# A change to a kernel

A Trainium2 kernel in Tile. Each change is traced through the code before it is run; then its result is given, and at the end why.

## The inputs

From the reference program:

~~~python
kernel_name = 'mk_seq_postln_d2_jaxref_r8_99f123'
~~~

The reference program's inputs, by name, type and shape:

~~~text
L0_attn_x: float32 [8, 256, 128]
L0_attn_W_dkv: float32 [128, 32]
L0_attn_W_uk: float32 [32, 512]
L0_attn_W_uv: float32 [32, 512]
L0_attn_W_dq: float32 [128, 64]
L0_attn_W_uq: float32 [64, 512]
L0_attn_W_qr: float32 [64, 256]
L0_attn_W_kr: float32 [128, 32]
L0_attn_W_out: float32 [512, 128]
L0_attn_idx_wq: float32 [128, 256]
L0_attn_idx_wk: float32 [128, 64]
L0_attn_idx_w: float32 [4]
L0_attn_raw_delta: float32 [16]
L0_ffn_Wr: float32 [128, 8]
L0_ffn_br: float32 [8]
L0_ffn_W1: float32 [8, 128, 512]
L0_ffn_W2: float32 [8, 512, 128]
L1_attn_A: float32 [128, 16, 16]
L1_attn_Bp: float32 [128, 16]
L1_attn_Cp: float32 [128, 16]
L1_attn_Dp: float32 [128]
L1_attn_Wg: float32 [128, 128]
L1_attn_bg: float32 [128]
L1_attn_gamma: float32 [128]
L1_attn_beta: float32 [128]
L1_ffn_enc_W: float32 [128, 256]
L1_ffn_enc_b: float32 [256]
L1_ffn_s2c_W: float32 [256, 64]
L1_ffn_s2c_b: float32 [64]
L1_ffn_rW1: float32 [64, 64]
L1_ffn_rb1: float32 [64]
L1_ffn_rW2: float32 [64, 8]
L1_ffn_rb2: float32 [8]
L1_ffn_We1: float32 [8, 64, 128]
L1_ffn_be1: float32 [8, 128]
L1_ffn_We2: float32 [8, 128, 64]
L1_ffn_be2: float32 [8, 64]
L1_ffn_c2s_W: float32 [64, 256]
L1_ffn_c2s_b: float32 [256]
L1_ffn_dec_W: float32 [256, 128]
L1_ffn_dec_b: float32 [128]
L1_ffn_ln_g: float32 [128]
L1_ffn_ln_b: float32 [128]
~~~

## The kernel

This version passes the check below. Parts that the changes do not touch are left out, as marked.

~~~python
import math
from contextlib import ExitStack
from itertools import chain
import numpy as np
import concourse.bass as bass
import concourse.tile as tile
from concourse import mybir
from concourse._compat import with_exitstack
F32 = mybir.dt.float32
U32 = mybir.dt.uint32
I32 = mybir.dt.int32
U8 = mybir.dt.uint8
AF = mybir.ActivationFunctionType
ALU = mybir.AluOpType
AX = mybir.AxisListType
PSUM = bass.MemoryType.PSUM
DRAM = bass.MemoryType.DRAM
P = 128
B, L, D = 8, 256, 128
NT = B * L // P
CKV, CQ, NH, DH, DR = 32, 64, 8, 64, 32
HALF = DR // 2
NIH = 4
KTS, LW = 96, 64
KPAST = KTS - LW
TB0 = 32
WIN = LW + TB0
KEYS = WIN + KPAST
NWIN = (L - LW) // TB0
NEG = -1.0e30
GONE = -3.0e38
UNSEEN = -2.0e38
E0, FFN0 = 8, 512
NS = 16
H1, M1, E1 = 256, 64, 8
HE1 = H1 // 2
EPS = 1e-5
SCALE = (DH + DR) ** -0.5
TB1 = 64
NK = L // TB1
NIOTA = 24
LN_EXP = "natural_log_exp_and_others"
GELU = "gelu_and_others"
SIGMOID = "sigmoid_and_others"
GROUPS = ((0, 6), (6, 2))
KW = TB1 - 1 + L
DCH = 4
SOON = 48
UNITS = 3
HALVES = ((0, 0), (0, 1), (1, 0), (2, 0), (1, 1), (2, 1))
HK = 8 * KPAST
def shape_constants():
    ident = np.eye(P, dtype=np.float32)
    rev = np.ascontiguousarray(ident[::-1])
    def no(ok, out=NEG):
        return np.where(ok, 0.0, out).astype(np.float32)
# ... lines 57 to 65 left out
    first = np.tile(np.arange(8, 0, -1, dtype=np.float32), (P, 1))
    count = np.tile(np.arange(NIOTA, dtype=np.float32), (P, 1))
# ... lines 68 to 79 left out
    before = np.triu(np.ones((P, P), np.float32), 1)
    return {"c_eye": np.concatenate([ident, rev, before, np.ones((P, P), np.float32), *own_rows], 1).astype(np.float32), "c_masks": masks, "c_angles": angles, "c_angles_g": angles_g}
@with_exitstack
def tile_two_layers(ctx: ExitStack, tc: tile.TileContext, a: dict, out: bass.AP):
    nc = tc.nc
    const = ctx.enter_context(tc.tile_pool(name="const", bufs=1))
    big = ctx.enter_context(tc.tile_pool(name="big", bufs=1))
    dram = ctx.enter_context(tc.tile_pool(name="dram", bufs=1, space=DRAM))
    banks = ctx.enter_context(ExitStack())
    psum = banks.enter_context(tc.tile_pool(name="psum", bufs=2, space=PSUM))
    def ps(tag, name):
        return psum.tile([P, 512], F32, tag=tag, name=name, bufs={"e": 1, "x": 3}.get(tag))
    def cload(name, shape, src, eng=None, slow=False, pool=const):
        t = pool.tile(shape, F32, tag=name, name=name)
        if slow:
            with nc.allow_non_contiguous_dma(reason="small parameter"):
                (eng or nc.sync).dma_start(out=t, in_=src)
        else:
            (eng or nc.sync).dma_start(out=t, in_=src)
        return t
    def row(name, src, n, pool=const):
        return cload(name, [1, n], src.rearrange("(o n) -> o n", o=1), pool=pool)
    def column(name, src, n, pool=const):
        return cload(name, [n, 1], src.rearrange("(n o) -> n o", o=1), slow=True, pool=pool)
    def spread(name, src, n, pool=const):
        return cload(name, [P, n], src.partition_broadcast(P), pool=pool)
    lw = ctx.enter_context(tc.tile_pool(name="lw", bufs=1))
    work = ctx.enter_context(tc.tile_pool(name="work", bufs=2))
    during = ctx.enter_context(ExitStack())
    att = during.enter_context(tc.tile_pool(name="att", bufs=2))
    asking = ctx.enter_context(ExitStack())
    ask = asking.enter_context(tc.tile_pool(name="ask", bufs=2))
    prepared = ctx.enter_context(ExitStack())
    prep = prepared.enter_context(tc.tile_pool(name="prep", bufs=1, side="right"))
# ... lines 114 to 118 left out
    dl = prep.tile([P, HALF + 1], F32, name="dl")
# ... lines 120 to 126 left out
    x = big.tile([P, NT, D], F32, name="x")
    nc.sync.dma_start(out=x[:, 0:2, :], in_=x_src[:, 0:2, :])
    eye = const.tile([P, 4 * P], F32, name="eye")
    ident, rev, before, every = (eye[:, u * P : (u + 1) * P] for u in range(4))
    eyes = att.tile([P, 4, P], F32, name="eyes", bufs=1)
# ... lines 132 to 135 left out
    masks = const.tile([P, edges[5]], F32, name="masks")
    m_ia, m_ib, first8, count, own = (masks[:, u:v] for u, v in zip(edges[:5], edges[1:6]))
    allowed = [att.tile([P, 8 * KEYS], F32, name=f"allowed{f}", bufs=1) for f in range(2)]
    nc.sync.dma_start(out=masks, in_=a["c_masks"][:, : edges[5]])
    ang = prep.tile([P, 2, 4, HALF], F32, name="ang")
# ... lines 141 to 143 left out
    wki = const.tile([P, 2 * DH], F32, name="wki")
    nc.scalar.dma_start(out=wki[:, 0:DH], in_=a["L0_attn_idx_wk"])
    nc.scalar.dma_start(out=wki[:, DH : 2 * DH], in_=a["L0_attn_idx_wk"])
    wkv = const.tile([P, 64], F32, name="wkv")
    nc.scalar.dma_start(out=wkv[:, 0:32], in_=a["L0_attn_W_kr"])
    nc.scalar.dma_start(out=wkv[:, 32:64], in_=a["L0_attn_W_dkv"])
    wuq = prep.tile([CQ, NH * DH], F32, name="wuq")
    nc.scalar.dma_start(out=wuq, in_=a["L0_attn_W_uq"])
    wuk = prep.tile([CKV, NH * DH], F32, name="wuk")
    nc.scalar.dma_start(out=wuk, in_=a["L0_attn_W_uk"])
    wdq = cload("wdq", [P, CQ], a["L0_attn_W_dq"])
    wq_all = const.tile([CQ, 512], F32, name="wq_all")
    nc.sync.dma_start(out=wq_all[:, 0:256], in_=a["L0_attn_W_qr"])
    ag = prep.tile([P, UNITS, 2, 2, HK], F32, name="ag")
# ... lines 158 to 165 left out
    eps = const.tile([P, 1], F32, name="eps")
    nc.vector.memset(eps, EPS)
    ones = const.tile([1, P], F32, name="ones")
    nc.vector.memset(ones, 1.0)
    minus_half = const.tile([P, NT], F32, name="minus_half")
    nc.vector.memset(minus_half, -0.5)
    zero = const.tile([P, D], F32, name="zero")
    nc.vector.memset(zero, 0.0)
    half_pi = prep.tile([P, 1], F32, name="half_pi")
    nc.vector.memset(half_pi, math.pi / 2)
    xgr = big.tile([P, TB1, NK, B], F32, name="xgr")
    tables = [dram.tile([L, CKV], F32, tag=f"table{b}", name=f"table{b}") for b in range(B)]
    lists = [dram.tile([192, KPAST], U8, tag=f"list{b}", name=f"list{b}") for b in range(B)]
    kpad = dram.tile([D, KW], F32, tag="kpad", name="kpad")
    onehot = const.tile([P, NT, E0], F32, name="onehot")
    best_prob = const.tile([P, NT], F32, name="best_prob")
    place = const.tile([P, NT], F32, name="place")
    places = const.tile([P, NT], U32, name="places")
    sorted_in = [dram.tile([(2 * n * E0 + E0 - 1) * P, D], F32, tag=f"in{b}", name=f"sorted_in{b}") for b, n in GROUPS]
    sorted_out = [dram.tile([(2 * n + E0 - 1) * P, D], F32, tag=f"out{b}", name=f"sorted_out{b}") for b, n in GROUPS]
    bases = []
    for k, (_, nb) in enumerate(GROUPS):
        bases.append(const.tile([P, E0], F32, name=f"base{k}"))
    qbds = [att.tile([P, 2, 4, NH, TB0], F32, tag=f"qbd{f}", name=f"qbd{f}", bufs=1) for f in range(2)]
    qws = [att.tile([2 * DR, 4, NH, TB0], F32, tag=f"qw{f}", name=f"qw{f}", bufs=1) for f in range(2)]
# ... lines 191 to 194 left out
    sg = prep.tile([P, HALF + 1], F32, name="sg")
    nc.vector.reciprocal(sg, dl)
    sh, ch, sd, cd = (prep.tile([P, HALF + 1], F32, name=name) for name in ("sh", "ch", "sd", "cd"))
# ... lines 198 to 200 left out
    cs = const.tile([P, 4, 4, HALF], F32, name="cs")
    cg = ask.tile([P, UNITS, 2, 2, HK], F32, name="cg", bufs=1)
    wql = wq_all[:, 256:512].rearrange("p (q r c) -> p q r c", q=NH // 2, r=2)
    wuvo = const.tile([P, 2, D], F32, name="wuvo")
    wgT = const.tile([P, D], F32, name="wgT")
    wr = lw.tile([P, E0], F32, name="wr")
    br = lw.tile([P, E0], F32, name="br")
    bg = lw.tile([P, D], F32, name="bg")
    def heads_on_partitions(w, n, name):
        t = prep.tile([P, NH // 2, n], F32, name=name)
        pt = ps("x", name + "_ps")
        for q in range(NH // 2):
            nc.tensor.transpose(pt[:, q * n : (q + 1) * n], w[:, q * P : (q + 1) * P], ident[:n, :n])
        yield
        nc.vector.tensor_copy(t.rearrange("p q n -> p (q n)"), pt[:, : NH // 2 * n])
        return t
    angled, clear = set(), set()
    def angles_of_gathered(u):
        cdp, sdp = cd[:, HALF:], sd[:, HALF:]
        for v in range(2):
            tg = prep.tile([P, 2, HK], F32, tag="tg", name=f"tg{u}_{v}", bufs=2)
            nc.vector.tensor_scalar_mul(tg, ag[:, u, :, 1 - v, :], sdp)
            nc.vector.scalar_tensor_tensor(
                cg[:, u, :, v, :], ag[:, u, :, v, :], cdp, tg, ALU.mult, ALU.add if v else ALU.subtract
            )
            yield
        angled.add(u)
    def preparation():
# ... lines 229 to 231 left out
        u1, u2, v1, v2 = (prep.tile([P, 4, HALF], F32, name=name) for name in ("u1", "u2", "v1", "v2"))
# ... lines 233 to 255 left out
    def further_preparation():
        nc.sync.dma_start(out=eye[:, P : 4 * P], in_=a["c_eye"][:, P : 4 * P])
        wuv = prep.tile([CKV, NH * DH], F32, name="wuv")
        nc.sync.dma_start(out=wuv, in_=a["L0_attn_W_uv"])
        wout = prep.tile([P, NH // 2, D], F32, name="wout")
        nc.sync.dma_start(out=wout, in_=a["L0_attn_W_out"].rearrange("(q p) e -> p q e", p=P))
        nc.sync.dma_start(out=x[:, 4:NT, :], in_=x_src[:, 4:NT, :])
        wg = prep.tile([P, D], F32, name="wg")
# ... lines 264 to 289 left out
        for k, (_, nb) in enumerate(GROUPS):
# ... lines 291 to 293 left out
    def cleared():
        for k, t in enumerate(sorted_in):
            n = t.shape[0] // P
            tv = t.rearrange("(p n) d -> p n d", p=P)
            for n0 in range(0, n, 4):
                m = min(4, n - n0)
                nc.sync.dma_start(out=tv[:, n0 : n0 + m, :], in_=zero.unsqueeze(1).to_broadcast([P, m, D]))
                yield
            clear.add(k)
    def transposed(src, name):
        n = src.shape[1]
        pt = ps("t", name + "_ps")
        for f in range(n):
            nc.tensor.transpose(pt[:, f * P : (f + 1) * P], src[:, f, :], ident)
        t = work.tile([P, 4 * P] if n > 2 else [P, 2 * P], F32, tag=f"xT{n}", name=name, bufs=4)
        nc.scalar.copy(t[:, : n * P], pt[:, : n * P])
        return t
    def transposed_steps(src, name, tag="x", copy=None):
        n = src.shape[1]
        pt = ps(tag, name + "_ps")
        for f in range(n):
            nc.tensor.transpose(pt[:, f * P : (f + 1) * P], src[:, f, :], ident)
        yield
        t = work.tile([P, 2 * P], F32, tag=f"xT{n}", name=name, bufs=4)
        (copy or nc.scalar.copy)(t[:, : n * P], pt[:, : n * P])
        yield
        return t
    def finish(steps):
        for _ in steps:
            pass
    def moments(src, n, tag):
        st = work.tile([P, n, 6], F32, tag=tag + "_st", name=tag + "_st")
        mv = work.tile([P, n, 2], F32, tag=tag + "_mv", name=tag + "_mv")
        for f in range(n):
            nc.vector.bn_stats(st[:, f, :], src[:, f, :])
        for f in range(n):
            nc.vector.bn_aggr(mv[:, f, :], st[:, f, :])
        return mv
    def normalised(dst, src, n, tag, on_pool=False):
        mv = moments(src, n, tag)
        rs = work.tile([P, n], F32, tag=tag + "_rs", name=tag + "_rs")
        if on_pool:
            ve = work.tile([P, n], F32, tag=tag + "_ve", name=tag + "_ve")
            nc.vector.tensor_scalar_add(ve, mv[:, :, 1], EPS)
            nc.gpsimd.tensor_tensor(rs, ve, minus_half[:, :n], ALU.pow)
        else:
            nc.scalar.activation(rs, mv[:, :, 1], AF.Ln, bias=eps)
            nc.scalar.activation(rs, rs, AF.Exp, scale=-0.5)
        for f in range(n):
            nc.vector.tensor_scalar(dst[:, f, :], src[:, f, :], mv[:, f, 0:1], rs[:, f : f + 1], ALU.subtract, ALU.mult)
    def normalised_steps(dst, src, n, tag):
        mv = moments(src, n, tag)
        yield
        rs = work.tile([P, n], F32, tag=tag + "_rs", name=tag + "_rs")
        nc.scalar.activation(rs, mv[:, :, 1], AF.Ln, bias=eps)
        nc.scalar.activation(rs, rs, AF.Exp, scale=-0.5)
        yield
        for f in range(n):
            nc.vector.tensor_scalar(dst[:, f, :], src[:, f, :], mv[:, f, 0:1], rs[:, f : f + 1], ALU.subtract, ALU.mult)
        yield
    def rotated(dst, src, tmp, table, n):
        nc.vector.tensor_mul(tmp[..., 0:HALF], src[..., HALF:DR], table[2])
        nc.vector.tensor_mul(tmp[..., HALF:DR], src[..., 0:HALF], table[3])
        yield
        nc.vector.tensor_mul(dst, src, table[0])
        yield
        nc.vector.tensor_add(dst, dst, tmp)
    def angle_table(at, shape):
        n = len(at)
        whole = cs[:, at[0] : at[0] + n].rearrange("p v u i -> p v (u i)")
        def over(t):
            return t.unsqueeze(2).to_broadcast(shape + [t.shape[-1]])
        return {
            0: over(whole[:, :, 0:DR]),
            2: over(whole[:, :, DR : DR + HALF]),
            3: over(whole[:, :, DR + HALF : 2 * DR]),
        }
    def picked(b, st):
        xb = x[:, 2 * b : 2 * b + 2, :]
# ... lines 373 to 382 left out
        qiT = ask.tile([P, 2, L], F32, tag="qiT", name=f"qiT_{b}", bufs=1)
        nc.scalar.copy(qiT.rearrange("p c t -> p (c t)"), pq)
        kiT = ask.tile([P, L], F32, tag="kiT", name=f"kiT_{b}", bufs=1)
        nc.scalar.copy(kiT, pk[:, :L])
        tab = att.tile([P, 2, 4, DR], F32, tag="tab", name=f"tab_{b}", bufs=3)
# ... lines 388 to 390 left out
        ak = ask.tile([P, 2, DR], F32, tag="ak", name=f"ak_{b}")
# ... lines 392 to 402 left out
        win = att.tile([WIN, NWIN, CKV], F32, tag="win", name=f"win_{b}", bufs=3)
# ... lines 404 to 406 left out
        def best(t0, n, m, f):
# ... lines 408 to 417 left out
            sc = ask.tile([P, 2, 2, 192], F32, tag="isc", name=f"isc_{b}_{t0}", bufs=1)
# ... lines 419 to 423 left out
            cur = ask.tile([P, 192], F32, tag="cur0", name=f"cur_{b}_{t0}")
# ... lines 425 to 430 left out
            top = ask.tile([P, KPAST], F32, tag="top", name=f"top_{b}_{t0}")
            idx = ask.tile([P, KPAST], U32, tag="idx", name=f"idx_{b}_{t0}")
            for r in range(KPAST // 8):
# ... lines 434 to 436 left out
                if r + 1 < KPAST // 8:
                    nxt = ask.tile([P, 192], F32, tag=f"cur{(r + 1) % 2}", name=f"cur_{b}_{t0}_{r}")
# ... lines 439 to 441 left out
            idxs = ask.tile([P, KPAST], U8, tag="idxs", name=f"idxs_{b}_{t0}")
# ... lines 443 to 446 left out
            for u in range((t0 - 64) // 64, (t0 - 64 + n) // 64):
                m = KTS if u == 0 else P
                ib = ask.tile([P, 16, 4 * KPAST], U8, tag=f"idxb{u}", name=f"idxb_{b}_{u}", bufs=1)
# ... lines 450 to 460 left out
    def gathered(b, st, halves):
        tab = st["tab"]
        def chosen(u, h):
            hot = []
            for k in range(2 if u == 2 else 1):
                m = (KTS if u == 0 else P, 64)[k]
                t = ask.tile([P, 2, 4, 4 * KPAST], F32, tag="hot", name=f"hot_{b}_{u}_{h}_{k}", bufs=3)
# ... lines 468 to 475 left out
        def rows_of(pt, c, hot):
            for k, m, t in hot:
                for i in range(4):
                    nc.tensor.matmul(
                        pt[DR * i : DR * (i + 1), :], tab[:m, k, c, :], t[:m, :, i, :],
                        start=k == 0, stop=k == len(hot) - 1,
                    )
        def turned(u, h, pm):
            t1 = ask.tile([P, 2, HK], F32, tag="gtmp", name=f"gtmp_{b}_{u}_{h}")
            nc.vector.tensor_mul(t1.rearrange("p v k -> p (v k)"), pm, cg[:, u, h].rearrange("p v k -> p (v k)"))
            return t1
        def complete(u, h, t1, pl):
            kg = att.tile([P, 2, 8, KPAST], F32, tag="kg", name=f"kg_{b}_{u}_{h}", bufs=7)
            kgf = kg.rearrange("p k q r -> p k (q r)")
            rows = att.tile([P, 8, CKV], F32, tag="rows", name=f"rows_{b}_{u}_{h}", bufs=7)
            nc.scalar.copy(kgf[:, 1], pl[:, :HK])
            nc.vector.transpose(out=rows.rearrange("p q c -> p (q c)"), in_=pl[:, :HK])
            nc.gpsimd.tensor_tensor(kgf[:, 0], t1[:, 0], t1[:, 1], ALU.add)
            gathers.append((st, u, h))
            st["kg", u, h] = kg, rows
# ... lines 496 to 517 left out
    def asked(b, st):
        xT, tab = st["xT"], st["tab"]
        tmk = ask.tile([P, 2, 1, DR], F32, tag="tmk", name=f"tmk_{b}")
# ... lines 521 to 524 left out
        cqT = ask.tile([CQ, 2, 4, TB0], F32, tag="cqT", name=f"cqT_{b}", bufs=1)
        nc.vector.tensor_copy(cqT, pc[:CQ, :L].rearrange("p (f q a) -> p f a q", f=2, a=4))
        yield
        kst = att.tile([2 * DR, L], F32, tag="kst", name=f"kst_{b}")
# ... lines 529 to 536 left out
        qd = att.tile([P, 2, 2, NH, TB0], F32, tag="qd", name=f"qd_{b}", bufs=1)
        ab = ask.tile([P, 2, NH, DR], F32, tag="rtmp", name=f"ab_{b}", bufs=1)
        mu = ask.tile([P, 2, NH, DR], F32, tag="mu", name=f"mu_{b}", bufs=1)
# ... lines 540 to 554 left out
        tmp = ask.tile([P, 2, NH, DR], F32, tag="rtmp", name=f"rtmp_{b}", bufs=1)
        qr = ask.tile([P, 2, NH, DR], F32, tag="qr", name=f"qr_{b}", bufs=1)
# ... lines 557 to 564 left out
    def as_weights(st, f):
        for i in range(4):
            rows = slice(TB0 * i, TB0 * (i + 1))
            nc.sync.dma_start(out=qbds[f][rows, :, i], in_=st["qd"][rows, f])
            for k in range(2):
                nc.sync.dma_start(out=qws[f][DR * k : DR * (k + 1), i], in_=st["qd"][rows, f, k])
    def placed(st, f):
        for i in range(4):
            copy = nc.scalar.copy if i < 2 else nc.vector.tensor_copy
            rows = slice(TB0 * i, TB0 * (i + 1))
            for k in range(2):
                copy(qws[f][DR * k : DR * (k + 1), i], st["qd"][rows, f, k])
            copy(qbds[f][rows, :, i], st["qd"][rows, f])
    class Group:
        def __init__(self, b, f, g, st):
            self.b, self.f, self.g, self.st = b, f, g, st
            self.name = f"{b}_{f}_{g}"
            self.fours = [self.four(j) for j in range(4)]
        def four(self, j):
            f, g, st = self.f, self.g, self.st
            kg, rows = st["kg", j // 2 + 1 if f else 0, g // 4]
            i = 4 * (j % 2) + g % 4
            return max(0, 4 * f + j - 2), kg[:, :, i, :], rows[:, i, :]
        def scores(self):
            f, g, st = self.f, self.g, self.st
            s = ps("s", f"s_{self.name}")
            for j, (w, _, _) in enumerate(self.fours):
                nc.tensor.matmul(
# ... lines 593 to 603 left out
            self.sm = att.tile([P, KEYS], F32, tag="sm", name=f"sm_{self.name}")
            self.stat = att.tile([P, 4], F32, tag="stat", name=f"stat_{self.name}", bufs=4)
# ... lines 606 to 609 left out
        def exponentials(self):
            nc.scalar.activation(
                self.sm, self.sm, AF.Exp, bias=self.stat[:, 0:1], scale=-1.0, accum_out=self.stat[:, 1:2]
            )
        def weights(self):
            nc.vector.reciprocal(self.stat[:, 2:3], self.stat[:, 1:2])
            self.en = att.tile([P, KEYS], F32, tag="en", name=f"en_{self.name}", bufs=3)
            nc.scalar.activation(self.en, self.sm, AF.Copy, scale=self.stat[:, 2:3])
        def turned(self):
            pe = ps("e", f"pe_{self.name}")
            for k in range(2):
                for i in range(4):
                    rows = slice(TB0 * i, TB0 * (i + 1))
                    nc.tensor.matmul(
                        pe[rows, k * P : (k + 1) * P], self.en[:, WIN:KEYS] if k else self.en[:, rows],
                        own_rows[i] if k else ident, start=True, stop=True,
                    )
            self.eT = att.tile([P, 2, P], F32, tag="eT", name=f"eT_{self.name}", bufs=3)
            nc.scalar.copy(self.eT.rearrange("p k t -> p (k t)"), pe[:, 0 : 2 * P])
        def latents(self):
            g, st = self.g, self.st
            if g == 0:
                st["po"] = ps("o", f"pav_{self.name}")
            for k in range(2):
                for j, (w, _, rows) in enumerate(self.fours):
                    js = slice(TB0 * j, TB0 * (j + 1))
                    nc.tensor.matmul(
                        st["po"][js, TB0 * g : TB0 * (g + 1)], rows if k else st["win"][:, w, :], self.eT[: P if k else WIN, k, js],
                        start=k == 0, stop=k == 1,
                    )
            if g % 4 == 3:
                for u in (1, 2) if self.f else (0,):
                    st["done", u, g // 4] = True
    def projected(b, f, st):
        if f == 0:
            st["x1p"] = work.tile([P, 2, D], F32, tag="x1p", name=f"x1p_{b}")
        x1p, po = st["x1p"], st["po"]
        olt = work.tile([P, NH, CKV], F32, tag="olt", name=f"olt_{b}_{f}")
        nc.vector.transpose(out=olt, in_=po[:, : TB0 * 8].rearrange("p (t h) -> p h t", h=NH))
        yield
        yield
        pt = ps("x", f"polT_{b}_{f}")
        for k in range(2):
            nc.tensor.transpose(pt[:, k * P : (k + 1) * P], olt[:, 4 * k : 4 * (k + 1), :].rearrange("p h c -> p (h c)"), ident)
        yield
        olT = work.tile([P, 2, P], F32, tag="olT", name=f"olT_{b}_{f}")
        nc.scalar.copy(olT.rearrange("p k t -> p (k t)"), pt[:, : 2 * P])
        yield
        yield
        pp = ps("o", f"pproj_{b}_{f}")
        for k in range(2):
            nc.tensor.matmul(pp[:, :D], olT[:, k, :], wuvo[:, k, :], start=k == 0, stop=k == 1)
        yield
        nc.vector.tensor_add(x1p[:, f, :], pp[:, :D], x[:, 2 * b + f, :])
        if f:
            yield
            yield from normalised_steps(x[:, 2 * b : 2 * b + 2, :], x1p, 2, "ln1")
            st["normed"] = True
            yield from routed0(b)
    def first_best(dst, val, n, top, tag):
        nc.vector.tensor_reduce(top, val, AX.X, ALU.max)
        nc.vector.tensor_tensor(dst, val, top.unsqueeze(2).to_broadcast([P, n, 8]), ALU.is_equal)
        nc.vector.tensor_mul(dst, dst, first8.unsqueeze(1).to_broadcast([P, n, 8]))
        lead = work.tile([P, n], F32, tag=tag + "_lead", name=tag + "_lead")
        nc.vector.tensor_reduce(lead, dst, AX.X, ALU.max)
        nc.vector.tensor_tensor(dst, dst, lead.unsqueeze(2).to_broadcast([P, n, 8]), ALU.is_equal)
    def routed0(b):
        k = next(k for k, (b0, nb) in enumerate(GROUPS) if b0 <= b < b0 + nb)
        ts = slice(2 * b, 2 * b + 2)
        x1T = yield from transposed_steps(x[:, ts, :], f"x1T_{b}")
        pr = ps("x", f"prt_{b}")
        for f in range(2):
            fs = slice(f * E0, (f + 1) * E0)
            nc.tensor.matmul(pr[:, fs], x1T[:, f * P : (f + 1) * P], wr, start=True, stop=True)
        yield
        rt = work.tile([P, 2, E0], F32, tag="rt", name=f"rt_{b}")
# ... lines 686 to 692 left out
        route = work.tile([P, 2, E0], F32, tag="route", name=f"route_{b}")
# ... lines 694 to 698 left out
        ohf = oh.rearrange("p t e -> p (t e)")
        pc = ps("x", f"pcount_{b}")
        nc.tensor.matmul(pc[:, : 2 * E0], before, ohf, start=True, stop=True)
        nc.tensor.matmul(pc[:, 2 * E0 : 4 * E0], every, ohf, start=True, stop=True)
        yield
        rank, cnt = (pc[:, u * 2 * E0 : (u + 1) * 2 * E0].rearrange("p (t e) -> p t e", e=E0) for u in range(2))
        base, at = bases[k], work.tile([P, 2, E0], F32, tag="mat", name=f"mat_{b}")
# ... lines 706 to 711 left out
        nc.vector.tensor_copy(places[:, ts], place[:, ts])
        while k not in clear:
            yield
        for f in range(2):
# ... lines 716 to 719 left out
            )
        state[b]["placed"] = True
        yield
    def listed(k, t0, nt, ns):
        used = work.tile([P, E0], F32, tag="mused", name=f"mused_{k}", bufs=1)
        ends = work.tile([P, E0], F32, tag="mends", name=f"mends_{k}", bufs=1)
        rows = work.tile([P, NIOTA], F32, tag="mrows", name=f"mrows_{k}", bufs=1)
        more = work.tile([P, E0, nt], F32, tag=f"mmore{k}", name=f"mmore_{k}", bufs=1)
        own = work.tile([P, E0], F32, tag="mown", name=f"mown_{k}", bufs=1)
# ... lines 729 to 741 left out
        past = work.tile([P, ns, E0], F32, tag=f"mpast{k}", name=f"mpast_{k}", bufs=1)
        whose = work.tile([P, ns, 2], F32, tag=f"mwhose{k}", name=f"mwhose_{k}", bufs=1)
# ... lines 744 to 755 left out
        expert = work.tile([P, ns, 2], I32, tag=f"mexpert{k}", name=f"mexpert_{k}", bufs=1)
        nc.vector.tensor_copy(expert, whose)
        yield
        less = work.tile([P, E0], F32, tag="mless", name=f"mless_{k}", bufs=1)
# ... lines 760 to 762 left out
        at = work.tile([P, nt, E0], F32, tag=f"mless{k}", name=f"mlesst_{k}", bufs=1)
        nc.vector.tensor_mul(at, onehot[:, t0 : t0 + nt, :], less.unsqueeze(1).to_broadcast([P, nt, E0]))
        short = work.tile([P, nt], F32, tag=f"mshort{k}", name=f"mshort_{k}", bufs=1)
        nc.vector.tensor_reduce(short, at, AX.X, ALU.add)
        nc.vector.scalar_tensor_tensor(short, short, float(P), place[:, t0 : t0 + nt], ALU.mult, ALU.add)
        shorti = work.tile([P, nt], U32, tag=f"mshorti{k}", name=f"mshorti_{k}", bufs=1)
# ... lines 769 to 772 left out
    def experts(k):
        b0, nb = GROUPS[k]
        t0, nt = 2 * b0, 2 * nb
        ns = nt + E0 - 1
        while not ex:
            yield
        expert, short = yield from listed(k, t0, nt, ns)
        alone = k == len(GROUPS) - 1
        xss = {}
        def number(i, u, most):
            return nc.values_load(
                expert[0:1, i, u : u + 1], engines=(engines.SP,), min_val=0, max_val=most,
                skip_runtime_bounds_check_because="counts of comparisons and sums of them, bounded by the shapes",
            )
        def rows(i):
            for v in range(i, min(i + 2, ns)):
                r = number(v, 1, sorted_in[k].shape[0] - P)
                xss[v] = ex[0].tile([P, D], F32, tag="mxs", name=f"mxs_{k}_{v}", bufs=6)
                nc.sync.dma_start(out=xss[v], in_=sorted_in[k][bass.ds(r, P), :])
        def loaded(i):
            e = number(i, 0, E0 - 1)
            w1 = ex[0].tile([P, FFN0], F32, tag="w1", name=f"w1_{k}_{i}", bufs=4)
            nc.sync.dma_start(out=w1, in_=a["L0_ffn_W1"][bass.ds(e, 1)].rearrange("e p f -> p (e f)"))
            w2 = ex[0].tile([P, FFN0 // P, D], F32, tag="w2", name=f"w2_{k}_{i}", bufs=4)
            nc.sync.dma_start(out=w2, in_=a["L0_ffn_W2"][bass.ds(e, 1)].rearrange("e (c p) d -> p (e c) d", p=P))
            return i, w1, w2
        def on_features(i, now):
            pt = ps("e" if alone else "x", f"pmxT_{k}_{i}")
            for u, (i_, _, _) in enumerate(now):
                nc.tensor.transpose(pt[:, u * P : (u + 1) * P], xss.pop(i_), ident)
            yield
            xsT = ex[0].tile([P, 2 * P], F32, tag="mxsT", name=f"mxsT_{k}_{i}", bufs=2)
            nc.vector.tensor_copy(xsT[:, : len(now) * P], pt[:, : len(now) * P])
            return xsT
        def stored(i, n, py):
            ys = ex[0].tile([P, 2, D], F32, tag="mys", name=f"mys_{k}_{i}")
            nc.vector.tensor_copy(ys[:, :n].rearrange("p u d -> p (u d)"), py[:, : n * D])
            nc.sync.dma_start(
                out=sorted_out[k][i * P : (i + n) * P, :].rearrange("(u p) d -> p u d", p=P), in_=ys[:, :n]
            )
        def two(i):
            return [loaded(v) for v in range(i, min(i + 2, ns))]
        if not alone:
            rows(0)
        now = two(0)
        if alone:
            rows(0)
        rows(2)
        if alone:
            state[B - 1]["listed"] = True
        for _ in range(3):
            yield
        xsT = yield from on_features(0, now)
        yield
        def hidden(i, now, xsT):
            ph = [ps("x", f"ph_{k}_{i}_{u}") for u in range(len(now))]
            for u, (_, w1, _) in enumerate(now):
                for c in range(FFN0 // P):
                    cs_ = slice(c * P, (c + 1) * P)
                    nc.tensor.matmul(ph[u][:, cs_], w1[:, cs_], xsT[:, u * P : (u + 1) * P], start=True, stop=True)
            return ph
        def gelus(i, ph):
            hT = [ex[0].tile([P, FFN0 // P, P], F32, tag="hT", name=f"hT_{k}_{i}_{u}", bufs=4) for u in range(len(ph))]
            for u, p in enumerate(ph):
                nc.scalar.activation(hT[u].rearrange("p c t -> p (c t)"), p, AF.Gelu)
            if not alone:
                nc.scalar.preload_act_table_set(LN_EXP)
            return hT
        def summed(i, now, hT):
            py = ps("o" if alone else "x", f"py_{k}_{i}")
            for u, (_, _, w2) in enumerate(now):
                for c in range(FFN0 // P):
                    nc.tensor.matmul(
                        py[:, u * D : (u + 1) * D], hT[u][:, c, :], w2[:, c, :], start=c == 0, stop=c == FFN0 // P - 1
                    )
            return i, len(now), py
        last = before_ = None
        for i in range(0, ns, 2):
            ph = hidden(i, now, xsT)
            if last:
                stored(*last)
                last = None
            if not alone:
                ahead = two(i + 2)
                rows(i + 4)
                yield
                hT = gelus(i, ph)
                if ahead:
                    xsT = yield from on_features(i + 2, ahead)
                else:
                    yield
                last = summed(i, now, hT)
                yield
            else:
                if before_:
                    last = summed(*before_)
                ahead = two(i + 2)
                rows(i + 4)
                if len(ahead) < 2:
                    state[B - 1]["loaded"] = True
                before_ = i, now, gelus(i, ph)
                if ahead:
                    xsT = yield from on_features(i + 2, ahead)
                yield
            now = ahead
        if alone:
            stored(*last)
            last = summed(*before_)
# ... lines 881 to 883 left out
        if alone:
            state[B - 1]["ended"] = True
        for b in range(b0, b0 + nb):
            back = returned(b, k, short[:, 2 * (b - b0) : 2 * (b - b0) + 2])
            if alone:
                next(back)
                sides.append((back, 1))
            else:
                if b - b0 < 3:
                    next(back)
                waiting.append((back, 1))
    waiting = []
    def returned(b, k, row):
        back = work.tile([P, 2, D], F32, tag="mback", name=f"mback_{b}", bufs=3)
        for f in range(2):
            nc.gpsimd.indirect_dma_start(
                out=back[:, f, :], out_offset=None, in_=sorted_out[k][:],
                in_offset=bass.IndirectOffsetOnAxis(ap=row[:, f : f + 1], axis=0),
            )
        yield
        yield
        acc = work.tile([P, 2, D], F32, tag="acc", name=f"acc_{b}")
        for f in range(2):
            t = 2 * b + f
            nc.vector.scalar_tensor_tensor(
                acc[:, f, :], back[:, f, :], best_prob[:, t : t + 1], x[:, t, :], ALU.mult, ALU.add
            )
        mv = moments(acc, 2, "ln2")
        rs = work.tile([P, 2], F32, tag="ln2_rs", name=f"ln2_rs_{b}")
        nc.vector.tensor_scalar_add(rs, mv[:, :, 1], EPS)
        yield
        nc.gpsimd.tensor_tensor(rs, rs, minus_half[:, :2], ALU.pow)
        yield
        for f in range(2):
            nc.vector.tensor_scalar(
                x[:, 2 * b + f, :], acc[:, f, :], mv[:, f, 0:1], rs[:, f : f + 1], ALU.subtract, ALU.mult
            )
        yield
        yield from gated(b)
    def gated(b):
        xb = x[:, 2 * b : 2 * b + 2, :]
        x2T = yield from transposed_steps(xb, f"x2T_{b}", tag=tags["gate"])
        pg = ps(tags["gate"], f"pg_{b}")
        for f in range(2):
            fs = slice(f * D, (f + 1) * D)
            nc.tensor.matmul(pg[:, fs], x2T[:, f * P : (f + 1) * P], wgT, start=True, stop=True)
        yield
        gt = work.tile([P, 2, D], F32, tag="gt", name=f"gt_{b}")
        gtf = gt.rearrange("p f d -> p (f d)")
        nc.vector.tensor_tensor(
            gt, pg[:, : 2 * D].rearrange("p (f d) -> p f d", d=D), bg.unsqueeze(1).to_broadcast([P, 2, D]), ALU.add
        )
        nc.scalar.activation(gtf, gtf, AF.Tanh, scale=0.5)
        yield
        sg = work.tile([P, 2, D], F32, tag="sgt", name=f"sgt_{b}")
        nc.vector.scalar_tensor_tensor(sg, gt, 1.0, xb, ALU.add, ALU.mult)
        yield
        pv = ps(tags["gate"], f"pv_{b}")
        for k in range(NK // 2):
            for r in range(2):
                rows = slice(TB1 * r, TB1 * (r + 1))
                nc.tensor.matmul(
                    pv[rows, 2 * TB1 * k : 2 * TB1 * (k + 1)], rev[:, P - TB1 * (k + 1) : P - TB1 * k], sg[:, :, rows],
                    start=True, stop=True,
                )
        yield
        nc.scalar.activation(
            xgr[:, :, :, b].rearrange("p d (f k) -> p k f d", f=2),
            pv[:, : NK * TB1].rearrange("p (k f d) -> p k f d", f=2, d=TB1), AF.Copy, scale=0.5,
        )
    def response():
        with tc.tile_pool(name="resp", bufs=1, side="right") as rp:
            nn = NS * NS
            amat = rp.tile([P, NS, NS], F32, name="amat")
            nc.sync.dma_start(out=amat, in_=a["L1_attn_A"])
            w = rp.tile([P, NS, NS], F32, name="wresp")
            nc.sync.dma_start(out=w[:, 0, :], in_=a["L1_attn_Bp"])
            u = rp.tile([P, NS, NS], F32, name="uresp")
            nc.sync.dma_start(out=u[:, 0, :], in_=a["L1_attn_Cp"])
            dp = rp.tile([P, 1], F32, name="dp")
            with nc.allow_non_contiguous_dma(reason="small parameter"):
                nc.sync.dma_start(out=dp, in_=a["L1_attn_Dp"].rearrange("(d o) -> d o", o=1))
            kt = rp.tile([P, KW], F32, name="kt")
            nc.vector.memset(kt, 0.0)
            def times(dst, x, y, n):
                last = None
                for n0 in range(0, n, 4):
                    rows = slice(n0, min(n0 + 4, n))
                    k = rows.stop - n0
                    t = rp.tile([P, 4, NS, NS], F32, tag="tmp", name="tmp", bufs=2)
# ... lines 974 to 985 left out
            while n < NS:
                yield from times(w[:, n : 2 * n, :], w[:, 0:n, :], power, n)
                sq = rp.tile([P, NS, NS], F32, tag=f"pow{n}", name=f"pow{n}")
                yield from times(sq, power, power, NS)
                power, n = sq, 2 * n
            for i in range(NS - 1):
                t = rp.tile([P, NS, NS], F32, tag="tmu", name="tmu")
# ... lines 993 to 995 left out
                nc.vector.tensor_reduce(u[:, i + 1, :], t, AX.X, ALU.add)
            yield from times(kt[:, TB1 - 1 : KW].rearrange("p (s t) -> p s t", t=NS), u, w.rearrange("p t n -> p n t"), NS)
            nc.vector.tensor_scalar(kt[:, TB1 - 1 : TB1], kt[:, TB1 - 1 : TB1], dp, 1.0, ALU.add, ALU.add)
            nc.sync.dma_start(out=kpad, in_=kt)
        ex.append(ctx.enter_context(tc.tile_pool(name="ex", bufs=2, side="right")))
    def toeplitz(first, t, end):
        kb = kpad[:]
        for d0 in range(first, end, DCH):
            for r in range(2):
                nc.sync.dma_start(
                    out=t[TB1 * r : TB1 * (r + 1), d0 - first : d0 - first + DCH, :],
                    in_=bass.AP(
                        tensor=kb.tensor, offset=kb.offset + (TB1 * r + d0) * KW, ap=[[1, TB1], [KW, DCH], [1, L]]
                    ),
                )
            yield
    toep = []
    soon = ctx.enter_context(ExitStack())
    def toeplitz_soon():
        asking.close()
        first = soon.enter_context(tc.tile_pool(name="soon", bufs=1, side="right"))
        toep.append((0, first.tile([P, SOON, L], F32, name="toep0")))
        sides.append((chain(range(8), toeplitz(*toep[0], SOON)), 1))
    state = [{} for _ in range(B)]
    groups = [(b, f, g) for b in range(B) for f in range(2) for g in range(8)]
    sides, ticks, tags = [], [0], {"gate": "x"}
    def tick():
        ticks[0] += 1
        for side in list(sides):
            if ticks[0] % side[1] == 0 and next(side[0], sides) is sides:
                sides.remove(side)
    def beginning(steps, every_=1):
        sides.append((steps, every_))
        yield
    def unready(b, f, g):
        st = state[b]
        return "kst" not in st or any(("kg", u, g // 4) not in st for u in ((1, 2) if f else (0,)))
    sides.append((picked(0, state[0]), 1))
    for _ in range(3):
        tick()
    sides.append((chain(preparation(), asked(0, state[0])), 1))
    while unready(0, 0, 0):
        tick()
    sides.append((chain(further_preparation(), beginning(response(), 1)), 1))
    late = [None, None, None]
    for n in range(len(groups) + 3):
        now = None
        if n < len(groups):
            b, f, g = groups[n]
            for k in range(1, B):
                if n == max(0, 16 * k - 22):
                    sides.append((picked(k, state[k]), 1))
            if (f, g) == (0, 5) and b + 1 < B:
                sides.append((asked(b + 1, state[b + 1]), 1))
            if (f, g) == (0, 1):
                as_weights(state[b], 1)
            while unready(b, f, g):
                tick()
            if b == B - 1 and not toep and not unready(b, 1, 7) and not unready(b, 1, 0):
                toeplitz_soon()
            now = Group(b, f, g, state[b])
            now.scores()
        third, second, _ = late
        if second:
            second.turned()
        if third:
            third.latents()
            if third.g == 7:
                then = [experts(k) for k, (b0, nb) in enumerate(GROUPS) if (b0 + nb - 1, 1) == (third.b, third.f)]
                ending = chain(projected(third.b, third.f, state[third.b]), *then)
                if n < len(groups) + 2:
                    sides.append((ending, 1))
        if now:
            now.exponentials()
# ... lines 1070 to 1075 left out
    tw = ctx.enter_context(tc.tile_pool(name="tw", bufs=1))
    conv = ctx.enter_context(ExitStack())
    cp = conv.enter_context(tc.tile_pool(name="conv", bufs=1, side="right"))
    toep.append((SOON, cp.tile([P, TB1 - SOON, L], F32, name="toep1")))
    finish(toeplitz(*toep[1], TB1))
    gamma, beta, lng, lnb = (tw.tile([P, D], F32, name=name) for name in ("gamma", "beta", "lng", "lnb"))
    encw = tw.tile([P, H1], F32, name="encw")
    encb, c2sb = (tw.tile([P, 2], F32, name=name) for name in ("encb", "c2sb"))
    s2cw = tw.tile([P, 2, 2, M1], F32, name="s2cw")
    s2cb = tw.tile([P, 1], F32, name="s2cb")
    we1 = tw.tile([P, E1 // 2, HE1], F32, name="we1")
    c2sw = tw.tile([P, H1], F32, name="c2sw")
    rw1 = tw.tile([P, 64], F32, name="rw1")
    rb1 = tw.tile([P, 1], F32, name="rb1")
    rw2 = tw.tile([P, E1], F32, name="rw2")
    rb2 = tw.tile([P, E1], F32, name="rb2")
    be1 = tw.tile([HE1, E1], F32, name="be1")
    we2 = tw.tile([HE1, E1, M1], F32, name="we2")
    be2 = tw.tile([E1, M1], F32, name="be2")
    decw = tw.tile([P, 2, D], F32, name="decw")
    decb = tw.tile([P, D], F32, name="decb")
# ... lines 1097 to 1123 left out
    for _ in range(5):
        next(loads)
    tags["gate"] = "s"
    def step(most):
        for steps in [ending] + [side[0] for side in sides[:most]]:
            if next(steps, sides) is sides:
                sides[:] = [side for side in sides if side[0] is not steps]
    while "placed" not in state[B - 1]:
        next(ending)
    nc.scalar.preload_act_table_set(GELU)
    sides.extend(waiting)
    while "listed" not in state[B - 1]:
        step(1)
    while "loaded" not in state[B - 1]:
        step(3)
    while "ended" not in state[B - 1] or sides:
        step(3)
        next(loads, None)
# ... lines 1142 to 1144 left out
    psum = banks.enter_context(tc.tile_pool(name="psum_conv", bufs=2, space=PSUM))
    y = tw.tile([P, NT, D], F32, name="y")
    yv = y.rearrange("p (b f) d -> p f d b", f=2)
    pick = tw.tile([P, NK, DCH * B], F32, name="pick")
# ... lines 1149 to 1151 left out
    def responses(w):
        py = [ps("os"[r], f"pconv_{w}_{r}") for r in range(2)]
        for u in range(2):
            for q in range(DCH):
# ... lines 1156 to 1162 left out
        ys = cp.tile([P, 2, 2 * L], F32, tag="ys", name=f"ys_{w}", bufs=2)
        for r in range(2):
            (nc.vector.tensor_copy if r % 2 else nc.scalar.copy)(ys[:, r, :], py[r])
        return ys
    def added(w, ys):
        pz = ps("t", f"padd_{w}")
        for k in range(NK):
            for i in range(4):
                r, u = divmod(i, 2)
                nc.tensor.matmul(
                    pz[32 * i : 32 * (i + 1), TB1 * k : L], pick[:, k, :], ys[:, r, u * L : (u + 1) * L - TB1 * k],
                    start=k == 0, stop=k == NK - 1,
                )
        zs = cp.tile([P, L], F32, tag="zs", name=f"zs_{w}", bufs=2)
        (nc.vector.tensor_copy if w % 2 else nc.scalar.copy)(zs, pz[:, :L])
        return zs
    def to_tokens(w, zs):
        pt = ps("m", f"pyT_{w}")
        for f in range(2):
            nc.tensor.transpose(pt[:, f * P : (f + 1) * P], zs[:, f * P : (f + 1) * P], ident)
        for f in range(2):
            (nc.vector.tensor_copy if f else nc.scalar.copy)(
                yv[:, f].rearrange("p (r d) b -> p r d b", r=2)[:, :, 2 * DCH * w : 2 * DCH * (w + 1), :],
                pt[:, f * P : (f + 1) * P].rearrange("p (r d b) -> p r d b", r=2, b=B),
            )
# ... lines 1188 to 1202 left out
    psum = ctx.enter_context(tc.tile_pool(name="psum_tail", bufs=1, space=PSUM))
    def bank(tag, name):
        return psum.tile([P, 512], F32, tag=tag, name=name, bufs={"h": 4, "r": 3, "pm": 1}[tag])
    work = ctx.enter_context(tc.tile_pool(name="tail", bufs=2))
    NB, TB = 4, 4
    nbe1 = tw.tile([HE1, E1], F32, name="nbe1")
    nc.vector.tensor_scalar_mul(nbe1, be1, -1.0)
    fixed = tw.tile([E1, M1], F32, name="fixed")
# ... lines 1211 to 1213 left out
    allf = tw.tile([E1, E1, M1], F32, name="allf")
# ... lines 1215 to 1219 left out
    gates_d = [dram.tile([E1, 512], F32, tag=f"gates{j}", name=f"gates{j}") for j in range(NB)]
    def spreads(src, tag, j):
        st = work.tile([P, TB, 6], F32, tag=tag + "_st", name=f"{tag}_st_{j}")
        mv = work.tile([P, TB, 2], F32, tag=tag + "_mv", name=f"{tag}_mv_{j}")
        rs = work.tile([P, TB], F32, tag=tag + "_rs", name=f"{tag}_rs_{j}")
        for f in range(TB):
            nc.vector.bn_stats(st[:, f, :], src[:, f, :])
        for f in range(TB):
            nc.vector.bn_aggr(mv[:, f, :], st[:, f, :])
        nc.vector.tensor_scalar_add(rs, mv[:, :, 1], EPS)
        nc.gpsimd.tensor_tensor(rs, rs, minus_half[:, :TB], ALU.pow)
        return mv, rs
    def with_residual(t, mv, rs, g, residual):
        for f in range(TB):
            nc.vector.scalar_tensor_tensor(t[:, f, :], t[:, f, :], mv[:, f, 0:1], g, ALU.subtract, ALU.mult)
        for f in range(TB):
            nc.vector.scalar_tensor_tensor(t[:, f, :], t[:, f, :], rs[:, f : f + 1], residual[:, f, :], ALU.mult, ALU.add)
    def shifts(mv, rs, tag, j):
        nb = work.tile([P, TB], F32, tag=tag + "_nb", name=f"{tag}_nb_{j}")
        nc.vector.scalar_tensor_tensor(nb, mv[:, :, 0], -1.0, rs, ALU.mult, ALU.mult)
        return nb
    def applied(dst, src, rs, nb):
        for f in range(TB):
            nc.scalar.activation(dst[:, f, :], src[:, f, :], AF.Identity, bias=nb[:, f : f + 1], scale=rs[:, f : f + 1])
    blocks = [{} for _ in range(NB)]
    def routed(j, st):
# ... lines 1246 to 1253 left out
        nb = shifts(mv, rs, "ln4", j)
# ... lines 1255 to 1261 left out
        x3T = work.tile([P, 512], F32, tag="x3T", name=f"x3T_{j}")
# ... lines 1263 to 1269 left out
        sp = work.tile([P, 2, 512], F32, tag="sp", name=f"enc_{j}")
# ... lines 1271 to 1279 left out
        cont = work.tile([P, 512], F32, tag="cont", name=f"cont_{j}", bufs=3)
# ... lines 1281 to 1287 left out
        r1 = work.tile([P, 2 * P], F32, tag="r1", name=f"r1_{j}")
# ... lines 1289 to 1298 left out
        lg = work.tile(full, F32, tag="lg", name=f"lg_{j}")
# ... lines 1300 to 1304 left out
        f1 = work.tile(full, F32, tag="f1", name=f"f1_{j}")
        f2 = work.tile(full, F32, tag="f2", name=f"f2_{j}")
        left = work.tile(full, F32, tag="left", name=f"left_{j}")
        g1 = work.tile([P, TB], F32, tag="g1", name=f"g1_{j}")
        g2 = work.tile([P, TB], F32, tag="g2", name=f"g2_{j}")
# ... lines 1310 to 1321 left out
        pg = bank("r", f"pgT_{j}")
# ... lines 1323 to 1325 left out
        gT = work.tile([E1, 512], F32, tag="gT", name=f"gT_{j}", bufs=3)
        nc.scalar.copy(gT, pg[:E1])
        nc.sync.dma_start(out=gates_d[j], in_=gT)
        gb = work.tile([P, E1, 512], F32, tag="gb", name=f"gb_{j}")
# ... lines 1330 to 1338 left out
    def mixed(j, st):
# ... lines 1340 to 1342 left out
        def hidden(h):
            ph = [bank("h", f"phe_{j}_{h}_{u}") for u in range(4)]
            for u in range(4):
                r, e2 = u % 2, 2 * h + u // 2
                rows = slice(r * M1, (r + 1) * M1)
                nc.tensor.matmul(ph[u], we1[rows, e2, :], cont[rows, :], start=True, stop=True)
            return ph
        def gated_by(h, ph):
            hg = work.tile([HE1, 4, 512], F32, tag="hg", name=f"hg_{j}_{h}")
            for u in range(4):
                e = 4 * h + u
                nc.vector.scalar_tensor_tensor(hg[:, u, :], ph[u], nbe1[:, e : e + 1], gb[:, e, :], ALU.max, ALU.mult)
            return hg
        def summed(h, hg):
            for u in range(4):
                rows = slice(u % 2 * M1, (u % 2 + 1) * M1)
                if h == 1 and u == 2:
                    for r in range(2):
                        toks = slice(r * 2 * P, (r + 1) * 2 * P)
                        nc.tensor.matmul(pm[r * M1 : (r + 1) * M1, toks], fixed, gT[:, toks], start=False, stop=False)
                nc.tensor.matmul(
                    pm[rows], we2[:, 4 * h + u, :], hg[:, u, :], start=h == 0 and u < 2, stop=h == 1 and u >= 2
                )
# ... lines 1366 to 1376 left out
        mixT = work.tile([P, 512], F32, tag="mixT", name=f"mixT_{j}")
# ... lines 1378 to 1383 left out
        sp = work.tile([P, 2, 512], F32, tag="sp", name=f"spk_{j}")
# ... lines 1385 to 1395 left out
        dec = work.tile([P, TB, D], F32, tag="dec", name=f"dec_{j}")
# ... lines 1397 to 1407 left out
        nb = shifts(mv, rs, "ln6", j)
        yield
        res = work.tile([P, TB, D], F32, tag="res", name=f"res_{j}")
        applied(res, dec, rs, nb)
        nc.sync.dma_start(out=out_v[:, ts, :], in_=res)
    def block(j):
        yield from routed(j, blocks[j])
        for _ in range(2):
            yield
        yield from mixed(j, blocks[j])
# ... lines 1418 to 1424 left out
_INS = [
# ... lines 1426 to 1433 left out
def kernel(**inputs):
# ... lines 1435 to 1439 left out
    for name, v in given.items():
        arrays[f"in_{name}_dram"] = v
        args[name] = nc.dram_tensor(f"in_{name}_dram", v.shape, mybir.dt.from_np(v.dtype), kind="ExternalInput").ap()
    out = nc.dram_tensor("out_0_dram", (B, L, D), F32, kind="ExternalOutput").ap()
# ... lines 1444 to 1448 left out
~~~

## The check

Each version is built for the chip and then run in the instruction-level simulator with its race detector on. The run must end, and the outputs must be finite and agree with the reference within bounds. A version can fail by a data race, a semaphore race, a deadlock, NaN or inf, wrong values, a read of memory that it has not written, or a refusal by the build. The simulator fills memory that was never written with NaN and refuses most reads of bytes that still belong to an earlier tile. Tile gives a tile its slot at its first write; tiles of one tag take their slots in the order in which the code first writes them, while other ready work may be reordered; a deadlock over slots is found when the kernel is built. The race detector takes semaphore waits and drains, with what follows from them, as order. Queue order serves between TensorE's matmuls and transposes, except in the row-tile case below; on another engine it does not order a compute instruction's write after an earlier compute instruction's read, whatever the distance. It also counts as data races, when nothing orders them, two engines on one PSUM bank and 32-partition quadrant, reads included; two matmuls from different row tiles of one tiling mode into one bank and quadrant; and two Pool instructions in which different Q7 cores both read or both write the same 16 partitions, the cores being counted from each operand's start partition. A wait on an engine's compute instruction covers its earlier compute instructions. Most reads of SBUF or PSUM bytes last written under another tensor's name are refused, padding included.

## Change 1, to the kernel above

~~~diff
--- before.py
+++ after.py
@@ -881,17 +881,20 @@
             yield
             nc.scalar.preload_act_table_set(SIGMOID)
         stored(*last)
-        if alone:
-            state[B - 1]["ended"] = True
         for b in range(b0, b0 + nb):
             back = returned(b, k, short[:, 2 * (b - b0) : 2 * (b - b0) + 2])
             if alone:
                 next(back)
-                sides.append((back, 1))
+                state[b]["back"] = back
             else:
                 if b - b0 < 3:
                     next(back)
                 waiting.append((back, 1))
+        if alone:
+            while sides:
+                yield
+            sides.extend((state[b]["back"], 1) for b in range(b0, b0 + nb))
+            state[B - 1]["ended"] = True
     waiting = []
     def returned(b, k, row):
         back = work.tile([P, 2, D], F32, tag="mback", name=f"mback_{b}", bufs=3)
@@ -922,8 +925,9 @@
         yield from gated(b)
     def gated(b):
         xb = x[:, 2 * b : 2 * b + 2, :]
-        x2T = yield from transposed_steps(xb, f"x2T_{b}", tag=tags["gate"])
-        pg = ps(tags["gate"], f"pg_{b}")
+        tag = "x" if b == B - 1 else tags["gate"]
+        x2T = yield from transposed_steps(xb, f"x2T_{b}", tag=tag)
+        pg = ps(tag, f"pg_{b}")
         for f in range(2):
             fs = slice(f * D, (f + 1) * D)
             nc.tensor.matmul(pg[:, fs], x2T[:, f * P : (f + 1) * P], wgT, start=True, stop=True)
@@ -938,7 +942,7 @@
         sg = work.tile([P, 2, D], F32, tag="sgt", name=f"sgt_{b}")
         nc.vector.scalar_tensor_tensor(sg, gt, 1.0, xb, ALU.add, ALU.mult)
         yield
-        pv = ps(tags["gate"], f"pv_{b}")
+        pv = ps(tag, f"pv_{b}")
         for k in range(NK // 2):
             for r in range(2):
                 rows = slice(TB1 * r, TB1 * (r + 1))
~~~

### Trace

1. Hunks. Hunk 1, end of `experts(k)`: for k = 1 the generators `back` for b = 6 and 7 are still started with `next(back)`, but kept in `state[b]["back"]`. `ended` is now set only after `while sides: yield`, when both are appended to `sides`. It touches issue order and tags `mback`, `acc`, `ln2_*`, `xT2`, `gt`, `sgt`. Hunk 2, `gated`: a local `tag` is "x" for b = 7, else `tags["gate"]`, for the transpose tile and `pg`. Hunk 3: `pv` uses the same `tag`.

2. Does `while sides: yield` end? Its driver is `while "ended" not in state[B - 1] or sides: step(3)`, and `step` advances `[ending] + sides[:3]`. `ending` is held separately: the chain is appended only `if n < len(groups) + 2`, and the last one arises at n = len(groups)+2. So `sides` does not contain the waiter itself. Each round advances up to three others, which do not wait on `ended`, so the list empties.

3. The release round: `ending` finds `sides` empty, extends by two, sets `ended`, and is exhausted. `next(steps, sides) is sides` then filters on `side[0] is not steps`, which keeps both backs. The outer condition still sees a non-empty `sides`, so they run to the end. Later `next(ending, sides)` calls only repeat the harmless filter.

4. Can `mback`, with three slots, deadlock? `mback_6` and `mback_7` are written by `next(back)` early, while their readers are now emitted only after all other sides. If 3, 4 or 5 had not yet been written, they would have only the one slot that 6 and 7 leave while those two are held. The counts decide.

5. A back takes 12 `next` calls: DMAs, nothing, acc, pow, scale, transposes, copy, `pg`, tanh, `sg`, `pv`, `xgr`. Backs 0, 1, 2 got one in `experts(0)` (`b - b0 < 3`), so 11 remain. Expert side: nt = 4, ns = 11, i = 0, 2, 4, 6, 8, 10. After `listed`, rounds 1 and 2 take the other bare yields, 3 and 4 the first `on_features` and a yield, 5 to 14 two each for i = 0..8 (`loaded` set at 13, where `two(10)` has one entry), 15 is i = 10. Round 16 reaches the yield before `preload_act_table_set(SIGMOID)`; round 17 does `stored` and starts 6 and 7.

6. Sides: backs 1 and 2 end by round 11, and back 0 sooner through `step(1)`. Backs 4 and 5 start at round 12 at the latest, and back 3 no later. Their third call, the `scalar_tensor_tensor` reading `back`, comes by round 14. So at round 17 `mback_3..5` are all written and their reads already emitted; 6 and 7 take freed slots. No later `mback` exists. This assumes no older side is left in front of `waiting`; the toeplitz side has 8 + 12 advances during the last batch, and the ticks in the main loop are partly left out, so that cannot be fully counted.

7. Other work tags when 6 and 7 advance in lockstep: `acc` has two bufs and exactly two users; `ln2_st`, `ln2_mv`, `ln2_rs`, `gt` and `sgt` likewise, and `xT2` has four. Predecessors are complete in program order, since 3 to 5 finish around round 23 and the pair enters afterwards. That is less overlap than before, with no cyclic wait.

8. PSUM tags. `ps` gives "x" three slots. Its earlier users here are `ph` tiles, at most two per i, read by `gelus`; the last, i = 10, is read in round 15. For k = 1 `on_features` uses "e" and `summed` uses "o". For b = 7, x2T_ps, `pg_7` and `pv_7` are each read before the generator ends, three sequential tiles in three slots. b = 6 uses "s" alone. Live tiles never share a bank, so tanh's VectorE input add and the ScalarE copies meet no foreign TensorE write without Tile's dependency.

9. Written bytes: transposes fill columns 0..255 and the copy reads `n * P` = 256. `pg` writes 2 × 128 columns, all read. `pv` writes rows 0-63 and 64-127 over columns 0-127 and 128-255; the reader takes `NK * TB1` = 256. All are `start=True`, so bits left in an "x" bank by `ph` do not enter the sums; the Trainium skill's PSUM page says such a matmul clears the bits and overwrites.

10. Did capturing `tag` at the start of `gated` change backs 0 to 5? They received at most one `next` before `tags["gate"] = "s"`, and `gated` begins after the fifth yield. The tag is "s" as before.

11. Data order: gathers from `sorted_out[1]` still follow `stored(*last)` in program order, so Tile orders them. `short` has no later writer in its tag `mshorti1`. `xgr[..., 6]` and `[..., 7]` are written before the driver loop exits, hence ahead of `responses`. Extra rounds only call `next(loads, None)`, safe when exhausted. `tanh` sits in the sigmoid set, as the ScalarE page lists.

12. Weighing: the riskiest new access is `mback_6`/`mback_7` held while older sides drain, closed by `for steps in [ending] + [side[0] for side in sides[:most]]` with the counts in step 6. The residue is an unseen leftover side. The forecast is a pass.

Verdict before the run: it passes the check (chance of passing: 90 in 100).

### Result

The version passed the check. It also gave the right result on a Trainium2 chip.

## Why change 1 passed

A near version read memory that it had not written, or went out of bounds:

~~~text
RuntimeError: Attempt to read data for sbuf tensor xgr_134 (id: 28) accessed memory that's partially uninitialized
~~~

From that version to this one:

~~~diff
--- before.py
+++ after.py
@@ -882,6 +882,4 @@
             nc.scalar.preload_act_table_set(SIGMOID)
         stored(*last)
-        if alone:
-            state[B - 1]["ended"] = True
         for b in range(b0, b0 + nb):
             back = returned(b, k, short[:, 2 * (b - b0) : 2 * (b - b0) + 2])
@@ -897,4 +895,5 @@
                 yield
             sides.extend((state[b]["back"], 1) for b in range(b0, b0 + nb))
+            state[B - 1]["ended"] = True
     waiting = []
     def returned(b, k, row):
~~~

The easiest place to break is the handoff of the last two generators. The driver runs `while "ended" not in state[B - 1] or sides: step(3)`, and `step` advances `ending` before the sides. With sides still left, `ending` meets `while sides: yield` and yields, and the last side may finish in that same round. Here `ended` is still missing, so another round follows. In it `ending` runs `sides.extend(...)` and then `state[B - 1]["ended"] = True` with no yield between, so the driver sees non-empty `sides` and drains both.

The near version set `ended` straight after `stored(*last)`. Once `sides` emptied, the driver's condition was false, so `ending` was never resumed. The generators of batches 6 and 7 had only their first `next(back)`, and their `nc.scalar.activation(xgr[:, :, :, b]...` was never emitted. That matches the message's partially uninitialized `xgr`; the reader is likely the convolution in `responses`, whose deciding lines are left out. The rule comes from the Python code.

Moving batch 7 to tag "x" holds as well: its three tiles are used in sequence in a tag of three slots, and the `ph` tiles before them are already read by `gelus`.

The trace in hindsight. The forecast was right. Step 3 decided it: it puts `extend` and `ended` in one advance of `ending`, so the loop cannot exit between them; step 11 adds that `xgr` is complete before the driver exits. The recount agrees: 12 calls per back, ns = 11, start of 6 and 7 in round 17, backs 3 to 5 read by round 14, 20 advances for the toeplitz side. Step 6 rested partly on left-out lines, assuming no older side ahead of `waiting`. The clean build settles that doubt about the `mback` slots for this code, and the chip run gave the right result.

To carry over. When a change defers generators to a list that a driver drains under a flag-or-list condition, check that no yield at which the list can empty lies between the setting of the flag and a later refill; otherwise the driver can leave before the refill, and the deferred writes are never emitted.
